# Expert FFN rework: split float32r first layer, bf16-split output bias, and a software-pipelined expert loop with operand preparation moved to the vector engine

A Trainium2 kernel in raw Bass, reviewed for correctness before it was run.

## The reference

~~~python
import numpy as np
import jax
import jax.numpy as jnp
def _softmax(x, axis=-1):
    return jax.nn.softmax(x, axis=axis)
def _gelu(x):
    return jax.nn.gelu(x, approximate=True)
def _silu(x):
    return jax.nn.silu(x)
def _sigmoid(x):
    return jax.nn.sigmoid(x)
def _layernorm(x, axis=-1, eps=1e-05):
    m = jnp.mean(x, axis=axis, keepdims=True)
    v = jnp.var(x, axis=axis, keepdims=True)
    return (x - m) / jnp.sqrt(v + eps)
def _scatter_add(tgt, idx, src, axis=0):
    return tgt.at[idx].add(src)
def _segment_sum(src, seg, n):
    return jax.ops.segment_sum(src, seg, n)
kernel_name = 'mk_prb_d1_jaxref_r8_ff5d57'
def setup_inputs(seed: int=0):
    np.random.seed(seed)
    _w = jnp.asarray
    def _L0_attn_setup():
        import jax, jax.numpy as jnp
        import numpy as np
        N_HEAD = 16
        N_EMBD = 128
        CHUNK = 64
        ROPE_BASE = 10000.0
        def _rope_tables(head_dim, chunk_size, dtype):
            inv_freq = 1.0 / ROPE_BASE ** (jnp.arange(0, head_dim, 2, dtype=jnp.float32) / head_dim)
            t = jnp.arange(chunk_size, dtype=jnp.float32)
            freqs = jnp.outer(t, inv_freq)
            return (jnp.cos(freqs).astype(dtype), jnp.sin(freqs).astype(dtype))
        def _apply_rope(x, cos, sin):
            d = x.shape[-1] // 2
            x1, x2 = (x[..., :d], x[..., d:])
            c = cos[None, None, :, None, :]
            s = sin[None, None, :, None, :]
            return jnp.concatenate([x1 * c + x2 * s, -x1 * s + x2 * c], axis=-1)
        key = jax.random.key(seed)
        k1, k2, k3 = jax.random.split(key, 3)
        B, T, C = (4, 512, N_EMBD)
        x = jax.random.normal(k1, (B, T, C), dtype=jnp.float32)
        w_attn = jax.random.normal(k2, (3 * C, C), dtype=jnp.float32) / np.sqrt(C)
        w_proj = jax.random.normal(k3, (C, C), dtype=jnp.float32) / np.sqrt(C)
        return {'x': x, 'w_attn': w_attn, 'w_proj': w_proj}
    _L0_attn_in = _L0_attn_setup()
    def _L0_ffn_setup():
        import jax, jax.numpy as jnp
        import numpy as np
        from jax import lax
        D = 128
        E = 8
        F = 512
        TOP_K = 2
        key = jax.random.key(seed)
        ks = jax.random.split(key, 8)
        s = 0.02
        return {'x': jax.random.normal(ks[0], (4, 256, D), dtype=jnp.float32), 'gate_w': jax.random.normal(ks[1], (D, E), dtype=jnp.float32) * s, 'gate_b': jnp.zeros((E,), dtype=jnp.float32), 'w1': jax.random.normal(ks[2], (E, D, F), dtype=jnp.float32) * s, 'b1': jnp.zeros((E, F), dtype=jnp.float32), 'w2': jax.random.normal(ks[3], (E, F, D), dtype=jnp.float32) * s, 'b2': jnp.zeros((E, D), dtype=jnp.float32)}
    _L0_ffn_in = _L0_ffn_setup()
    _d = {'L0_attn_x': _L0_attn_in['x'], 'L0_attn_w_attn': _L0_attn_in['w_attn'], 'L0_attn_w_proj': _L0_attn_in['w_proj'], 'L0_ffn_gate_w': _L0_ffn_in['gate_w'], 'L0_ffn_gate_b': _L0_ffn_in['gate_b'], 'L0_ffn_w1': _L0_ffn_in['w1'], 'L0_ffn_b1': _L0_ffn_in['b1'], 'L0_ffn_w2': _L0_ffn_in['w2'], 'L0_ffn_b2': _L0_ffn_in['b2']}
    _x0 = _d['L0_attn_x']
    _d['L0_attn_x'] = jax.random.normal(jax.random.fold_in(jax.random.key(seed), 1), (2, 2048, 128), dtype=_x0.dtype)
    del _x0
    return _d
def reference(L0_attn_x, L0_attn_w_attn, L0_attn_w_proj, L0_ffn_gate_w, L0_ffn_gate_b, L0_ffn_w1, L0_ffn_b1, L0_ffn_w2, L0_ffn_b2):
    def _L0_attn_ref(x, w_attn, w_proj):
        import jax, jax.numpy as jnp
        import numpy as np
        N_HEAD = 16
        N_EMBD = 128
        CHUNK = 64
        ROPE_BASE = 10000.0
        def _rope_tables(head_dim, chunk_size, dtype):
            inv_freq = 1.0 / ROPE_BASE ** (jnp.arange(0, head_dim, 2, dtype=jnp.float32) / head_dim)
            t = jnp.arange(chunk_size, dtype=jnp.float32)
            freqs = jnp.outer(t, inv_freq)
            return (jnp.cos(freqs).astype(dtype), jnp.sin(freqs).astype(dtype))
        def _apply_rope(x, cos, sin):
            d = x.shape[-1] // 2
            x1, x2 = (x[..., :d], x[..., d:])
            c = cos[None, None, :, None, :]
            s = sin[None, None, :, None, :]
            return jnp.concatenate([x1 * c + x2 * s, -x1 * s + x2 * c], axis=-1)
        B, T, C = x.shape
        H, cs = (N_HEAD, CHUNK)
        d = C // H
        nc = T // cs
        qkv = jnp.einsum('btc,fc->btf', x, w_attn)
        q, k, v = jnp.split(qkv, 3, axis=2)
        q = q.reshape(B, nc, cs, H, d)
        k = k.reshape(B, nc, cs, H, d)
        v = v.reshape(B, nc, cs, H, d)
        cos, sin = _rope_tables(d, cs, x.dtype)
        q = _apply_rope(q, cos, sin)
        k = _apply_rope(k, cos, sin)
        scale = 1.0 / np.sqrt(d)
        scores = jnp.einsum('bnqhd,bnkhd->bnhqk', q, k) * scale
        p = jax.nn.softmax(scores, axis=-1)
        y = jnp.einsum('bnhqk,bnkhd->bnqhd', p, v)
        y = y.reshape(B, T, C)
        return jnp.einsum('btc,oc->bto', y, w_proj)
    def _L0_ffn_ref(x, gate_w, gate_b, w1, b1, w2, b2):
        import jax, jax.numpy as jnp
        import numpy as np
        from jax import lax
        D = 128
        E = 8
        F = 512
        TOP_K = 2
        B, S, _ = x.shape
        flat = x.reshape(-1, D)
        T = flat.shape[0]
        logits = flat @ gate_w + gate_b
        topv, topi = lax.top_k(logits, TOP_K)
        topw = jax.nn.softmax(topv.astype(jnp.float32), axis=-1).astype(x.dtype)
        routing = jnp.zeros_like(logits).at[jnp.arange(T)[:, None], topi].set(topw)
        def body(acc, params):
            W1e, b1e, W2e, b2e, we = params
            h = jax.nn.gelu(flat @ W1e + b1e, approximate=False)
            out = h @ W2e + b2e
            return (acc + out * we[:, None], None)
        init = jnp.zeros_like(flat)
        final, _ = lax.scan(body, init, (w1, b1, w2, b2, routing.T))
        return final.reshape(B, S, D)
    x = L0_attn_x
    xn = _layernorm(x, axis=-1)
    x = x + _L0_attn_ref(xn, L0_attn_w_attn, L0_attn_w_proj) + _L0_ffn_ref(xn, L0_ffn_gate_w, L0_ffn_gate_b, L0_ffn_w1, L0_ffn_b1, L0_ffn_w2, L0_ffn_b2)
    return x
_drawn_inputs = setup_inputs
def setup_inputs(seed=0):
    import zlib
    import numpy as np
    out = dict(_drawn_inputs(seed))
    spreads = {'L0_ffn_gate_b': (0.0, 0.1), 'L0_ffn_b1': (0.0, 0.492), 'L0_ffn_b2': (0.0, 0.1)}
    factors = {}
    for name, (base, spread) in spreads.items():
        noise = np.random.default_rng([zlib.crc32(name.encode()), seed]).standard_normal(out[name].shape)
        drawn = base * np.exp(spread * noise) if base else spread * noise
        out[name] = jnp.asarray(drawn.astype(out[name].dtype))
    for name, factor in factors.items():
        out[name] = (out[name] * factor).astype(out[name].dtype)
    return out
~~~

## The kernel before

This version passed the check below.

~~~python
from contextlib import ExitStack
import numpy as np
import concourse.bass as bass
from concourse import mybir
F32 = mybir.dt.float32
BF16 = mybir.dt.bfloat16
ALU = mybir.AluOpType
ACT = mybir.ActivationFunctionType
AX = mybir.AxisListType
P = 128
C = 128
H = 16
D = C // H
CHUNK = 64
PAIRS = H // 2
SLOTS = CHUNK // D
E = 8
F = 512
FK = F // P
EPS = 1e-5
ROPE_BASE = 10000.0
SCALE = float(D) ** -0.5
GROUPS = 4
C_ID, C_COS, C_SIN, C_REV, C_END = 0, P, P + D, P + 2 * D, P + 2 * D + E
def constants():
    out = np.zeros((P, C_END), np.float32)
    out[:, C_ID:C_ID + P] = np.eye(P, dtype=np.float32)
    freq = (1.0 / ROPE_BASE ** (np.arange(0, D, 2, dtype=np.float32) / D)).astype(np.float32)
    angle = np.outer(np.arange(P) % CHUNK, freq).astype(np.float32)
    out[:, C_COS:C_COS + D] = np.concatenate([np.cos(angle), np.cos(angle)], 1)
    out[:, C_SIN:C_SIN + D] = np.concatenate([np.sin(angle), -np.sin(angle)], 1)
    out[:, C_REV:C_REV + E] = np.arange(E, 0, -1)
    return out
def build(nc, x, w_attn, w_proj, gate_w, gate_b, w1, b1, w2, b2, const, out):
    N = x.shape[0] * x.shape[1]
    T = N // P
    GT = T // GROUPS
    BLK = 512
    NB = N // BLK
    BT = BLK // P
    x_v = x.rearrange("b s c -> (b s) c").rearrange("(t p) c -> p t c", p=P)
    out_v = out.rearrange("b s c -> (b s) c").rearrange("(t p) c -> p t c", p=P)
    wa_v = w_attn.rearrange("(g f) c -> f g c", f=P)
    w2_v = w2.rearrange("e (k f) d -> e f k d", f=P)
    b1_v = b1.rearrange("e (k f) -> (e k) f", f=P)
    with ExitStack() as ctx:
        def sb(name, shape, dt=F32):
            return ctx.enter_context(nc.sbuf_tensor(name, shape, dt))
        def two(name, shape, dt=F32):
            return [sb(f"{name}{i}", shape, dt) for i in range(2)]
        def ps(name, shape, dt=F32):
            return ctx.enter_context(nc.psum_tensor(name, shape, dt))
        def sem(name):
            return ctx.enter_context(nc.semaphore(name))
        cst = sb("cst", [P, C_END])
        ident = cst[:, C_ID:C_ID + P]
        ident16 = sb("ident16", [P, P], BF16)
        acc = sb("acc", [P, T, C])
        xnT = sb("xnT", [C, T, P])
        xn = two("xn", [P, GT, C])
        sq = two("sq", [P, GT, C])
        stat = sb("stat", [P, 8, T])
        wa = sb("wa", [P, 3, C])
        wp = sb("wp", [P, C])
        wqkT = sb("wqkT", [C, 2 * C])
        wvT = sb("wvT", [C, C])
        wpT = sb("wpT", [C, C])
        gw = sb("gw", [C, E])
        gb = sb("gb", [P, E])
        lg = sb("lg", [P, T, E])
        lg2 = sb("lg2", [P, T, E])
        hot1 = sb("hot1", [P, T, E])
        hot2 = sb("hot2", [P, T, E])
        tmp = sb("tmp", [P, T, E])
        rt = sb("rt", [P, T, E])
        top = sb("top", [P, 8, T])
        xq = two("xq", [C, P])
        xv = two("xv", [C, P])
        qk = two("qk", [P, 2 * H, 2, D // 2])
        ra = two("ra", [P, 2 * H, 2, D // 2])
        rb = two("rb", [P, 2 * H, 2, D // 2])
        rot = two("rot", [P, 2 * C])
        res = sb("res", [P, 2, 2 * C])
        part = two("part", [P, 3, 2, H, D], BF16)
        pack = two("pack", [P, 2, H, SLOTS, D], BF16)
        qT = two("qT", [P, PAIRS, P], BF16)
        kbd = two("kbd", [P, PAIRS, 2, 2, CHUNK], BF16)
        mx = two("mx", [P, H])
        pr = two("pr", [P, 2, H // 2, CHUNK])
        prT = two("prT", [P, PAIRS, P])
        vbd = two("vbd", [P, 2, PAIRS, 32])
        osb = two("osb", [P, 2 * P])
        den = two("den", [P, PAIRS, 2])
        yn = two("yn", [P, H, D])
        yT = two("yT", [C, P])
        w1s = two("w1s", [C, F])
        w2s = two("w2s", [P, FK, C])
        b1n = sb("b1n", [E * FK, P])
        b1s = sb("b1s", [P, FK])
        b1T = sb("b1T", [P, E * FK])
        b2row = sb("b2row", [1, E, C])
        ones = sb("ones", [1, P])
        hT = two("hT", [P, FK, BLK])
        psQ = ps("psQ", [P, 512])
        psQT = ps("psQT", [P, PAIRS, P], BF16)
        psKT = ps("psKT", [P, PAIRS, P], BF16)
        psS = ps("psS", [P, 2, 512])
        psPT = ps("psPT", [P, 2, 512])
        psY = ps("psY", [P, 512])
        s_const = sem("s_const")
        s_x = [sem(f"s_x{g}") for g in range(GROUPS)]
        s_wa, s_wp, s_gate, s_bias = sem("s_wa"), sem("s_wp"), sem("s_gate"), sem("s_bias")
        s_ident16, s_zero = sem("s_ident16"), sem("s_zero")
        s_wT, s_wTsb = sem("s_wT"), sem("s_wTsb")
        s_dve = sem("s_dve")
        cuts = [sem(f"cut{i}") for i in range(4)]
        centred, squared, vared, rooted, normed = (
            sem("centred"), sem("squared"), sem("vared"), sem("rooted"), sem("normed"))
        turned, xnT_ready, logits_done = sem("turned"), sem("xnT_ready"), sem("logits_done")
        s_gap, s_gapexp, s_routed = sem("s_gap"), sem("s_gapexp"), sem("s_routed")
        xq_ready, xv_ready = sem("xq_ready"), sem("xv_ready")
        qk_done, v_done, qk_out, v_out = sem("qk_done"), sem("v_done"), sem("qk_out"), sem("v_out")
        roped, rot_ready, parted, packed = sem("roped"), sem("rot_ready"), sem("parted"), sem("packed")
        qT_done, kT_done, qT_out, kT_out = sem("qT_done"), sem("kT_done"), sem("qT_out"), sem("kT_out")
        scored, maxed, shifted, exped = sem("scored"), sem("maxed"), sem("shifted"), sem("exped")
        prT_done, prT_out0, prT_out1 = sem("prT_done"), sem("prT_out0"), sem("prT_out1")
        pv_done, o_out, yn_done, inverted, y_norm = (
            sem("pv_done"), sem("o_out"), sem("yn_done"), sem("inverted"), sem("y_norm"))
        yT_done, yT_out, proj_done, attended = (
            sem("yT_done"), sem("yT_out"), sem("proj_done"), sem("attended"))
        s_w1 = [sem(f"s_w1{i}") for i in range(2)]
        s_w2 = [sem(f"s_w2{i}") for i in range(2)]
        h_done, h_act, o_done, o_added = (
            sem("h_done"), sem("h_act"), sem("o_done"), sem("o_added"))
        s_b1s = sem("s_b1s")
        s_out = sem("s_out")
        LAST = 5
        def steps(engine, step):
            first, end = LAST + 1, T - 2
            for s in range(first):
                step(s, s % 2)
            with engine.Fori(first, end - 1, 2) as s:
                step(s, 0)
                step(s + 1, 1)
            for s in range(end, T + LAST):
                step(s, s % 2)
        def live(s, lag):
            return not isinstance(s, int) or 0 <= s - lag < T
        def need(engine, semaphore, value):
            if not isinstance(value, int) or value > 0:
                engine.wait_ge(semaphore, value)
        def need_alone(engine, semaphore, value):
            if not isinstance(value, int) or value > 0:
                engine.wait_ge(s_const, 16)
                engine.wait_ge(semaphore, value)
        block = ctx.enter_context(nc.Block())
        @block.sync
        def _(sp):
            sp.dma_start(cst[:], const).then_inc(s_const, 16)
            for g in range(GROUPS):
                sp.dma_start(acc[:, g * GT:(g + 1) * GT, :], x_v[:, g * GT:(g + 1) * GT, :]).then_inc(s_x[g], 16)
                if g == 0:
                    sp.dma_start(gw[:], gate_w).then_inc(s_gate, 16)
                    sp.dma_start(gb[:], gate_b.partition_broadcast(P)).then_inc(s_gate, 16)
                    sp.dma_start(wa[:], wa_v).then_inc(s_wa, 16)
                    sp.dma_start(wp[:], w_proj).then_inc(s_wp, 16)
            sp.dma_start(b1n[:], b1_v).then_inc(s_bias, 16)
            sp.dma_start(b2row[:], b2.rearrange("(o e) d -> o e d", o=1)).then_inc(s_bias, 16)
            for e in range(2):
                sp.dma_start(w1s[e][:], w1[e]).then_inc(s_w1[e], 16)
                sp.dma_start(w2s[e][:], w2_v[e]).then_inc(s_w2[e], 16)
            with sp.Fori(2, E - 1, 2) as e:
                for u in range(2):
                    sp.wait_ge(o_done, (e + u - 1) * NB + 2)
                    sp.dma_start(w1s[u][:], w1[e + u]).then_inc(s_w1[u], 16)
                    sp.dma_start(w2s[u][:], w2_v[e + u]).then_inc(s_w2[u], 16)
            sp.wait_ge(o_added, E * NB + 2)
            sp.dma_start(out_v, acc[:]).then_inc(s_out, 16)
            sp.wait_ge(s_out, 16)
        @block.tensor
        def _(pe):
            pe.wait_ge(s_const, 16)
            pe.wait_ge(s_wa, 16)
            for g in range(3):
                pe.transpose(psQ[:, g * P:(g + 1) * P], wa[:, g, :], ident)
            pe.wait_ge(s_wp, 16)
            pe.transpose(psQ[:, 3 * P:4 * P], wp[:], ident).then_inc(s_wT, 1)
            pe.wait_ge(s_bias, 32)
            pe.transpose(psPT[:, 0, 0:E * FK], b1n[:], ident[0:E * FK, 0:E * FK]).then_inc(s_wT, 1)
            pe.wait_ge(s_gate, 32)
            for g in range(GROUPS):
                pe.wait_ge(normed, g + 1)
                for j in range(GT):
                    if j % 4 == 0 and g > 0:
                        pe.wait_ge(xnT_ready, 2 * (g - 1) + j // 4 + 1)
                    ins = pe.transpose(psS[:, j // 4, (j % 4) * P:(j % 4 + 1) * P], xn[g % 2][:, j, :], ident)
                    if j % 4 == 3:
                        ins.then_inc(turned, 1)
                for j in range(GT):
                    if j % 4 == 0:
                        pe.wait_ge(xnT_ready, 2 * g + j // 4 + 1)
                    t = g * GT + j
                    ins = pe.matmul(psY[:, t * E:(t + 1) * E], xnT[:, t, :], gw[:], start=True, stop=True)
            ins.then_inc(logits_done, 1)
            def step(s, u):
                if live(s, 3):
                    t, w = s - 3, (u + 1) % 2
                    need(pe, qT_out, t + 1)
                    need(pe, kT_out, t + 1)
                    for h in range(2):
                        need(pe, shifted, 2 * t + h - 1)
                        for p in range(h * PAIRS // 2, (h + 1) * PAIRS // 2):
                            for c in range(2):
                                r = slice(c * CHUNK, (c + 1) * CHUNK)
                                col = (p % 4) * P
                                ins = pe.matmul(psS[r, h, col:col + P], qT[w][:, p, r],
                                                kbd[w][:, p, c, :, :], start=True, stop=True)
                        ins.then_inc(scored, 1)
                if live(s, 0):
                    need(pe, xq_ready, s + 1)
                    need(pe, qk_out, s)
                    need(pe, v_out, s - 3)
                    if isinstance(s, int) and s == 0:
                        pe.wait_ge(s_wTsb, 5)
                    pe.matmul(psQ[:, 0:2 * C], xq[u][:], wqkT[:], start=True, stop=True).then_inc(qk_done, 1)
                if live(s, 3):
                    t, w = s - 3, (u + 1) % 2
                    need(pe, xv_ready, t + 1)
                    if not live(s, 0):
                        need(pe, qk_out, T)
                        need(pe, v_out, t)
                    for c in range(2):
                        for h2 in range(2):
                            wv = wvT[:].rearrange("c (p h d) -> c p h d", h=2, d=D)[:, :, h2, :]
                            col = 2 * C + c * CHUNK
                            ins = pe.matmul(psQ[h2 * CHUNK:(h2 + 1) * CHUNK, col:col + CHUNK],
                                            xv[w][:, c * CHUNK:(c + 1) * CHUNK], wv, start=True, stop=True)
                    ins.then_inc(v_done, 1)
                if live(s, 5):
                    t, w = s - 5, (u + 1) % 2
                    need(pe, o_out, t + 1)
                    for q in range(2):
                        ins = pe.transpose(psY[:, q * P:(q + 1) * P], osb[w][:, q * P:(q + 1) * P], ident)
                    ins.then_inc(yn_done, 1)
                if live(s, 4):
                    t, w = s - 4, u
                    for h in range(2):
                        need(pe, exped, 2 * t + h + 1)
                        need(pe, (prT_out0, prT_out1)[h], t)
                        for p in range(4):
                            ins = pe.transpose(psPT[:, h, p * P:(p + 1) * P],
                                               pr[w][:, h, 2 * p:2 * p + 2, :], ident)
                        ins.then_inc(prT_done, 1)
                if live(s, 5):
                    t, w = s - 5, (u + 1) % 2
                    need(pe, y_norm, t + 1)
                    pe.transpose(psY[:, 2 * P:3 * P], yn[w][:].rearrange("p h d -> p (h d)"), ident).then_inc(yT_done, 1)
                if live(s, 2):
                    t, w = s - 2, u
                    need(pe, packed, t + 1)
                    need(pe, qT_out, t)
                    for p in range(PAIRS):
                        ins = pe.transpose(psQT[:, p, :], pack[w][:, 0, 2 * p:2 * p + 2, :, :], ident16[:])
                    ins.then_inc(qT_done, 1)
                if live(s, 5):
                    t, w = s - 5, (u + 1) % 2
                    need(pe, yT_out, t + 1)
                    pe.matmul(psY[:, 3 * P:4 * P], yT[w][:], wpT[:], start=True, stop=True).then_inc(proj_done, 1)
                if live(s, 2):
                    t, w = s - 2, u
                    need(pe, kT_out, t)
                    for p in range(PAIRS):
                        ins = pe.transpose(psKT[:, p, :], pack[w][:, 1, 2 * p:2 * p + 2, :, :], ident16[:])
                    ins.then_inc(kT_done, 1)
                if live(s, 4):
                    t, w = s - 4, u
                    need(pe, prT_out0, t + 1)
                    need(pe, prT_out1, t + 1)
                    need(pe, v_out, t + 1)
                    need(pe, attended, t)
                    for p in range(PAIRS):
                        for c in range(2):
                            col = (p // 4) * P + c * CHUNK
                            ins = pe.matmul(psY[32 * (p % 4):32 * (p % 4) + 32, col:col + CHUNK],
                                            vbd[w][:, c, p, :], prT[w][:, p, c * CHUNK:(c + 1) * CHUNK],
                                            start=True, stop=True, tile_position=(0, 32 * (p % 4)))
                    ins.then_inc(pv_done, 1)
            steps(pe, step)
            def expert_block(e, u, b, ub):
                n = e * NB + b
                pe.wait_ge(s_w1[u], (e - u) * 8 + 16)
                pe.wait_ge(s_w2[u], (e - u) * 8 + 16)
                for k in range(FK):
                    pe.wait_ge(h_act, n * FK + k - 1 + 2)
                    pe.matmul(psS[:, k % 2, :], w1s[u][:, k * P:(k + 1) * P],
                              xnT[:, bass.ts(b, BT), :], start=True, stop=True).then_inc(h_done, 1)
                pe.wait_ge(h_act, n * FK + FK + 2)
                pe.wait_ge(o_added, n - 1 + 2)
                for j in range(BT):
                    for k in range(FK):
                        pe.matmul(psPT[:, ub, j * P:(j + 1) * P], hT[ub][:, k, j * P:(j + 1) * P],
                                  w2s[u][:, k, :], start=(k == 0), stop=False)
                    ins = pe.matmul(psPT[:, ub, j * P:(j + 1) * P], ones[:], b2row[:, e, :],
                                    start=False, stop=True)
                ins.then_inc(o_done, 1)
                return ins
            pe.wait_ge(attended, T)
            pe.wait_ge(s_bias, 32)
            pe.wait_ge(s_zero, 1)
            with pe.Fori(0, E - 1, 2) as e:
                for u in range(2):
                    with pe.Fori(0, NB - 1, 2) as b:
                        expert_block(e + u, u, b, 0)
                        expert_block(e + u, u, b + 1, 1)
        @block.scalar
        def _(act):
            act.wait_ge(s_wT, 1)
            act.activation(wqkT[:], psQ[:, 0:2 * C], ACT.Copy).then_inc(s_wTsb, 1)
            act.activation(wvT[:], psQ[:, 2 * C:3 * C], ACT.Copy, scale=1.0).then_inc(s_wTsb, 1)
            act.activation(wpT[:], psQ[:, 3 * C:4 * C], ACT.Copy).then_inc(s_wTsb, 1)
            act.wait_ge(s_const, 16)
            act.activation(ident16[:], ident, ACT.Copy).then_inc(s_wTsb, 1)
            act.sem_inc(h_act, 2)
            act.sem_inc(o_added, 2)
            act.sem_inc(o_done, 2)
            act.wait_ge(s_wT, 2)
            act.activation(b1T[:], psPT[:, 0, 0:E * FK], ACT.Copy).then_inc(s_wTsb, 1)
            for g in range(GROUPS):
                act.wait_ge(centred, g + 1)
                if g >= 2:
                    act.wait_ge(vared, g - 1)
                act.activation(sq[g % 2][:], xn[g % 2][:], ACT.Square).then_inc(squared, 1)
                act.wait_ge(vared, g + 1)
                act.activation(stat[:, 3, g * GT:(g + 1) * GT], stat[:, 2, g * GT:(g + 1) * GT],
                               ACT.Sqrt).then_inc(rooted, 1)
                for b in range(2):
                    act.wait_ge(turned, 2 * g + b + 1)
                    act.activation(xnT[:, g * GT + 4 * b:g * GT + 4 * b + 4, :], psS[:, b, :],
                                   ACT.Copy).then_inc(xnT_ready, 1)
            act.wait_ge(s_gap, 1)
            act.activation(top[:, 3, :], top[:, 2, :], ACT.Exp).then_inc(s_gapexp, 1)
            def exp_half(t, w, h):
                need(act, shifted, 2 * t + h + 1)
                act.activation(pr[w][:, h, :, :], pr[w][:, h, :, :], ACT.Exp, scale=SCALE).then_inc(exped, 1)
            def step(s, u):
                if live(s, 3):
                    exp_half(s - 3, (u + 1) % 2, 0)
                if live(s, 0):
                    need(act, qk_done, s + 1)
                    need(act, v_done, s - 2)
                    need(act, roped, s - 1)
                    act.activation(qk[u][:].rearrange("p h a d -> p (h a d)"), psQ[:, 0:2 * C],
                                   ACT.Copy).then_inc(qk_out, 1)
                if live(s, 3):
                    t, w = s - 3, (u + 1) % 2
                    need(act, v_done, t + 1)
                    need(act, pv_done, t - 1)
                    for h2 in range(2):
                        r = slice(h2 * CHUNK, (h2 + 1) * CHUNK)
                        src = psQ[r, 2 * C:3 * C].rearrange("k (c p d) -> k c p d", c=2, d=D)
                        ins = act.activation(vbd[w][r, :, :, h2 * D:(h2 + 1) * D], src, ACT.Copy)
                    ins.then_inc(v_out, 1)
                if live(s, 4):
                    t, w = s - 4, u
                    need(act, prT_done, 2 * t + 1)
                    need(act, pv_done, t - 1)
                    act.activation(prT[w][:, 0:4, :], psPT[:, 0, :], ACT.Copy).then_inc(prT_out0, 1)
                if live(s, 3):
                    exp_half(s - 3, (u + 1) % 2, 1)
                if live(s, 2):
                    t, w = s - 2, u
                    need(act, kT_done, t + 1)
                    need(act, scored, 2 * (t - 1))
                    for h2 in range(2):
                        r = slice(h2 * CHUNK, (h2 + 1) * CHUNK)
                        src = psKT[r, :, :].rearrange("r p (c k) -> r p c k", c=2)
                        ins = act.activation(kbd[w][r, :, :, h2, :], src, ACT.Copy)
                    ins.then_inc(kT_out, 1)
                if live(s, 4):
                    t, w = s - 4, u
                    need(act, pv_done, t + 1)
                    need(act, yn_done, t - 1)
                    act.activation(osb[w][:], psY[:, 0:2 * P], ACT.Copy).then_inc(o_out, 1)
            act.wait_ge(s_zero, 1)
            steps(act, step)
            act.wait_ge(s_bias, 32)
            def gelu_block(n, ub, e):
                act.wait_ge(o_done, n - 1 + 2)
                for k in range(FK):
                    need(act, h_done, n * FK + k + 1)
                    act.activation(hT[ub][:, k, :], psS[:, k % 2, :], ACT.Gelu,
                                   bias=b1s[:, k:k + 1]).then_inc(h_act, 1)
            with act.Fori(0, E) as e:
                act.wait_ge(h_act, e * NB * FK + 2)
                act.activation(b1s[:], b1T[:, bass.ts(e, FK)], ACT.Copy).then_inc(s_b1s, 1)
                act.wait_ge(s_b1s, e + 1)
                with act.Fori(0, NB - 1, 2) as b:
                    gelu_block(e * NB + b, 0, e)
                    gelu_block(e * NB + b + 1, 1, e)
        @block.vector
        def _(dve):
            chain = [0]
            def link(ins):
                chain[0] += 1
                ins.then_inc(s_dve, 1)
                dve.wait_ge(s_dve, chain[0])
            for b in range(2):
                link(dve.memset(kbd[b][:], 0.0))
                link(dve.memset(vbd[b][:], 0.0))
                link(dve.memset(vbd[b][0:CHUNK, :, :, 2 * D], 1.0))
                link(dve.memset(vbd[b][CHUNK:P, :, :, 2 * D + 1], 1.0))
            dve.memset(ones[:], 1.0).then_inc(s_zero, 1)
            def wide(v):
                return v.unsqueeze(2).broadcast_to([P, GT, C])
            for g in range(GROUPS):
                r = slice(g * GT, (g + 1) * GT)
                dve.wait_ge(s_x[g], 16)
                link(dve.tensor_reduce(stat[:, 0, r], acc[:, r, :], AX.X, ALU.add))
                link(dve.tensor_scalar(stat[:, 1, r], stat[:, 0, r], 1.0 / C, None, ALU.mult))
                if g >= 2:
                    dve.wait_ge(turned, 2 * (g - 1))
                dve.tensor_tensor(xn[g % 2][:], acc[:, r, :], wide(stat[:, 1, r]), ALU.subtract).then_inc(centred, 1)
                dve.wait_ge(squared, g + 1)
                link(dve.tensor_reduce(stat[:, 4, r], sq[g % 2][:], AX.X, ALU.add))
                dve.tensor_scalar(stat[:, 2, r], stat[:, 4, r], 1.0 / C, EPS, ALU.mult, ALU.add).then_inc(vared, 1)
                dve.wait_ge(rooted, g + 1)
                link(dve.reciprocal(stat[:, 5, r], stat[:, 3, r]))
                link(dve.tensor_tensor(stat[:, 6, r], stat[:, 5, r], stat[:, 5, r], ALU.mult))
                link(dve.tensor_tensor(stat[:, 7, r], stat[:, 6, r], stat[:, 2, r], ALU.mult))
                link(dve.tensor_scalar(stat[:, 6, r], stat[:, 7, r], -0.5, 1.5, ALU.mult, ALU.add))
                link(dve.tensor_tensor(stat[:, 7, r], stat[:, 6, r], stat[:, 5, r], ALU.mult))
                dve.tensor_tensor(xn[g % 2][:], xn[g % 2][:], wide(stat[:, 7, r]), ALU.mult).then_inc(normed, 1)
            def per_expert(v):
                return v.unsqueeze(2).broadcast_to([P, T, E])
            rev = cst[:, C_REV:C_REV + E].unsqueeze(1).broadcast_to([P, T, E])
            bias = gb[:].unsqueeze(1).broadcast_to([P, T, E])
            dve.wait_ge(logits_done, 1)
            link(dve.tensor_tensor(lg[:], psY[:, 0:T * E].rearrange("p (t e) -> p t e", e=E), bias, ALU.add))
            def pick(values, largest, hot):
                link(dve.tensor_reduce(largest, values, AX.X, ALU.max))
                link(dve.tensor_tensor(tmp[:], values, per_expert(largest), ALU.is_equal))
                link(dve.tensor_tensor(tmp[:], tmp[:], rev, ALU.mult))
                link(dve.tensor_reduce(top[:, 7, :], tmp[:], AX.X, ALU.max))
                link(dve.tensor_tensor(hot, tmp[:], per_expert(top[:, 7, :]), ALU.is_equal))
            pick(lg[:], top[:, 0, :], hot1[:])
            link(dve.scalar_tensor_tensor(out=lg2[:], in0=hot1[:], scalar=-3e38, in1=lg[:], op0=ALU.mult, op1=ALU.add))
            pick(lg2[:], top[:, 1, :], hot2[:])
            dve.tensor_tensor(top[:, 2, :], top[:, 1, :], top[:, 0, :], ALU.subtract).then_inc(s_gap, 1)
            dve.wait_ge(s_gapexp, 1)
            link(dve.tensor_scalar(top[:, 4, :], top[:, 3, :], 1.0, None, ALU.add))
            link(dve.reciprocal(top[:, 5, :], top[:, 4, :]))
            link(dve.tensor_tensor(top[:, 6, :], top[:, 5, :], top[:, 3, :], ALU.mult))
            link(dve.tensor_tensor(rt[:], hot1[:], per_expert(top[:, 5, :]), ALU.mult))
            link(dve.tensor_tensor(tmp[:], hot2[:], per_expert(top[:, 6, :]), ALU.mult))
            link(dve.tensor_tensor(rt[:], rt[:], tmp[:], ALU.add))
            def stage_q(t, w):
                need(dve, qk_done, t - 1)
                dve.tensor_copy(xq[w][:], xnT[:, bass.ds(t, 1), :].rearrange("c a p -> c (a p)")
                                if not isinstance(t, int) else xnT[:, t, :]).then_inc(xq_ready, 1)
            def stage_v(t, w):
                need(dve, v_done, t - 1)
                dve.tensor_copy(xv[w][:], xnT[:, bass.ds(t, 1), :].rearrange("c a p -> c (a p)")
                                if not isinstance(t, int) else xnT[:, t, :]).then_inc(xv_ready, 1)
            def largest(t, w, h):
                need(dve, scored, 2 * t + h + 1)
                need(dve, shifted, 2 * (t - 1))
                dve.tensor_reduce(mx[w][:, h * 8:(h + 1) * 8], psS[:, h, :].rearrange("p (h k) -> p h k", k=CHUNK),
                                  AX.X, ALU.max).then_inc(maxed, 1)
            def shift(t, w, h):
                need(dve, maxed, 2 * t + h + 1)
                need(dve, prT_done, 2 * (t - 2) + h + 1)
                dve.tensor_tensor(pr[w][:, h, :, :], psS[:, h, :].rearrange("p (h k) -> p h k", k=CHUNK),
                                  mx[w][:, h * 8:(h + 1) * 8].unsqueeze(2).broadcast_to([P, 8, CHUNK]),
                                  ALU.subtract).then_inc(shifted, 1)
            def step(s, u):
                if live(s, 3):
                    t, w = s - 3, (u + 1) % 2
                    largest(t, w, 0)
                    shift(t, w, 0)
                    largest(t, w, 1)
                if live(s, 5):
                    t, w = s - 5, (u + 1) % 2
                    need(dve, yn_done, t + 1)
                    need(dve, y_norm, t - 1)
                    o = psY[:, 0:2 * P].rearrange("p (a b) -> p a b", b=32)
                    dve.reciprocal(den[w][:], o[:, :, 2 * D:2 * D + 2]).then_inc(inverted, 1)
                    need(dve, inverted, t + 1)
                    need(dve, yT_done, t - 1)
                    dve.tensor_tensor(yn[w][:].rearrange("p (a b) d -> p a b d", b=2),
                                      o[:, :, 0:2 * D].rearrange("p a (b d) -> p a b d", b=2),
                                      den[w][:].unsqueeze(3).broadcast_to([P, PAIRS, 2, D]),
                                      ALU.mult).then_inc(y_norm, 1)
                if live(s, 3):
                    shift(s - 3, (u + 1) % 2, 1)
                if live(s, 5):
                    t, w = s - 5, (u + 1) % 2
                    need(dve, yT_done, t + 1)
                    need(dve, proj_done, t - 1)
                    dve.tensor_copy(yT[w][:], psY[:, 2 * P:3 * P]).then_inc(yT_out, 1)
                if live(s, 4):
                    t, w = s - 4, u
                    need(dve, prT_done, 2 * t + 2)
                    need(dve, pv_done, t - 1)
                    dve.tensor_copy(prT[w][:, 4:8, :], psPT[:, 1, :].rearrange("p (a b) -> p a b", a=4)).then_inc(prT_out1, 1)
                if live(s, 5):
                    t = s - 5
                    need(dve, proj_done, t + 1)
                    a = acc[:, bass.ds(t, 1), :].rearrange("p a c -> p (a c)") if not isinstance(t, int) else acc[:, t, :]
                    dve.tensor_tensor(a, a, psY[:, 3 * P:4 * P], ALU.add).then_inc(attended, 1)
                if live(s, 2):
                    t, w = s - 2, u
                    need(dve, qT_done, t + 1)
                    need(dve, scored, 2 * (t - 1))
                    dve.tensor_copy(qT[w][:], psQT[:]).then_inc(qT_out, 1)
                if live(s, 0):
                    need(dve, qk_out, s + 1)
                    need(dve, rot_ready, s - 1)
                    cos = cst[:, C_COS:C_COS + D].rearrange("p (a d) -> p a d", a=2)
                    sin = cst[:, C_SIN:C_SIN + D].rearrange("p (a d) -> p a d", a=2)
                    dve.tensor_tensor(ra[u][:], qk[u][:], cos.unsqueeze(1).broadcast_to([P, 2 * H, 2, D // 2]), ALU.mult)
                    for a in range(2):
                        ins = dve.tensor_tensor(rb[u][:, :, a, :], qk[u][:, :, 1 - a, :],
                                                sin[:, a, :].unsqueeze(1).broadcast_to([P, 2 * H, D // 2]), ALU.mult)
                    ins.then_inc(roped, 1)
                if live(s, 1):
                    t, w = s - 1, (u + 1) % 2
                    need(dve, parted, t + 1)
                    need(dve, kT_done, t - 1)
                    for i, n in enumerate((3, 3, 2)):
                        dve.tensor_copy(pack[w][:, 0, :, 3 * i:3 * i + n, :],
                                        part[w][:, i, 0, :, :].unsqueeze(2).broadcast_to([P, H, n, D]))
                        ins = dve.tensor_copy(pack[w][:, 1, :, 3 * i:3 * i + n, :],
                                              part[w][:, 0:n, 1, :, :].rearrange("p i h d -> p h i d"))
                    ins.then_inc(packed, 1)
                if live(s, -1):
                    stage_q(s + 1, (u + 1) % 2)
                if live(s, 2):
                    stage_v(s - 2, u)
            stage_q(0, 0)
            steps(dve, step)
            def add_block(n, b, ub, e):
                dve.wait_ge(o_done, n + 1 + 2)
                for j in range(BT):
                    t = b * BT + j
                    a = acc[:, bass.ds(t, 1), :].rearrange("p a c -> p (a c)")
                    ins = dve.scalar_tensor_tensor(out=a, in0=psPT[:, ub, j * P:(j + 1) * P],
                                                   scalar=rt[:, bass.ds(t, 1), bass.ds(e, 1)].rearrange("p a c -> p (a c)"),
                                                   in1=a, op0=ALU.mult, op1=ALU.add)
                ins.then_inc(o_added, 1)
            dve.wait_ge(attended, T)
            with dve.Fori(0, E) as e:
                with dve.Fori(0, NB - 1, 2) as b:
                    add_block(e * NB + b, b, 0, e)
                    add_block(e * NB + b + 1, b + 1, 1, e)
        @block.gpsimd
        def _(pool):
            def flat(v):
                return v.rearrange("p h a d -> p (h a d)")
            def step(s, u):
                if live(s, 1):
                    t, w = s - 1, (u + 1) % 2
                    parts = [part[w][:, i, :, :, :].rearrange("p q h d -> p (q h d)") for i in range(3)]
                    need(pool, roped, t + 1)
                    need(pool, packed, t - 1)
                    pool.tensor_tensor(rot[w][:], flat(ra[w][:]), flat(rb[w][:]), ALU.add).then_inc(rot_ready, 1)
                    need_alone(pool, rot_ready, t + 1)
                    pool.tensor_copy(parts[0], rot[w][:]).then_inc(cuts[0], 1)
                    need(pool, cuts[0], t + 1)
                    pool.tensor_tensor(res[:, 0, :], rot[w][:], parts[0], ALU.subtract).then_inc(cuts[1], 1)
                    need_alone(pool, cuts[1], t + 1)
                    pool.tensor_copy(parts[1], res[:, 0, :]).then_inc(cuts[2], 1)
                    need(pool, cuts[2], t + 1)
                    pool.tensor_tensor(res[:, 1, :], res[:, 0, :], parts[1], ALU.subtract).then_inc(cuts[3], 1)
                    need_alone(pool, cuts[3], t + 1)
                    pool.tensor_copy(parts[2], res[:, 1, :]).then_inc(parted, 1)
            steps(pool, step)
_INS = ['L0_attn_x', 'L0_attn_w_attn', 'L0_attn_w_proj', 'L0_ffn_gate_w', 'L0_ffn_gate_b', 'L0_ffn_w1',
        'L0_ffn_b1', 'L0_ffn_w2', 'L0_ffn_b2']
def kernel(**inputs):
    import numpy as _np
    import concourse.bacc as _bacc
    from concourse import mybir as _mybir
    from concourse.bass_utils import run_bass_kernel_spmd as _run
    nc = _bacc.Bacc("TRN2", target_bir_lowering=False, num_devices=1)
    arrays, args = {}, []
    given = {name: _np.ascontiguousarray(inputs[name]) for name in _INS}
    given["const"] = constants()
    for name, a in given.items():
        arrays[f"in_{name}_dram"] = a
        args.append(nc.dram_tensor(f"in_{name}_dram", a.shape, _mybir.dt.from_np(a.dtype), kind="ExternalInput").ap())
    shape = given["L0_attn_x"].shape
    args.append(nc.dram_tensor("out_0_dram", shape, _mybir.dt.float32, kind="ExternalOutput").ap())
    build(nc, *args)
    r = _run(nc, [arrays], core_ids=[0])
    return r.results[0]["out_0_dram"]
~~~

## The change

The first expert matmul is replaced by three float32r matmuls over high and low parts of `w1` and of the normalised tokens, which keeps near-fp32 accuracy at lower TensorE cost. The output bias is cut into three bf16 rows, so that one K=3 bf16 matmul adds it. On TensorE the loop is skewed so that the hidden layer of block b+1 is issued before the output layer of block b, hiding the Gelu latency. VectorE prepares each expert's split weights and bias one expert ahead, and the `w1` prefetch is released as soon as the split is done.

~~~diff
--- before.py
+++ after.py
@@ -2,8 +2,9 @@
 import numpy as np
 import concourse.bass as bass
 from concourse import mybir
 F32 = mybir.dt.float32
+F32R = mybir.dt.float32r
 BF16 = mybir.dt.bfloat16
 ALU = mybir.AluOpType
 ACT = mybir.ActivationFunctionType
 AX = mybir.AxisListType
@@ -95,12 +96,19 @@
         yT = two("yT", [C, P])
         w1s = two("w1s", [C, F])
         w2s = two("w2s", [P, FK, C])
         b1n = sb("b1n", [E * FK, P])
-        b1s = sb("b1s", [P, FK])
+        b1s = two("b1s", [P, FK])
         b1T = sb("b1T", [P, E * FK])
         b2row = sb("b2row", [1, E, C])
-        ones = sb("ones", [1, P])
+        b2a = sb("b2a", [1, 2, E * C])
+        b2cut = sb("b2cut", [1, 3, E * C], BF16)
+        b2p = sb("b2p", [3, E, C], BF16)
+        ones3 = sb("ones3", [3, P], BF16)
+        w1h = two("w1h", [C, F], F32R)
+        w1l = two("w1l", [C, F], F32R)
+        xh = sb("xh", [C, T, P], F32R)
+        xl = sb("xl", [C, T, P], F32R)
         hT = two("hT", [P, FK, BLK])
         psQ = ps("psQ", [P, 512])
         psQT = ps("psQT", [P, PAIRS, P], BF16)
         psKT = ps("psKT", [P, PAIRS, P], BF16)
@@ -131,9 +139,11 @@
         s_w1 = [sem(f"s_w1{i}") for i in range(2)]
         s_w2 = [sem(f"s_w2{i}") for i in range(2)]
         h_done, h_act, o_done, o_added = (
             sem("h_done"), sem("h_act"), sem("o_done"), sem("o_added"))
-        s_b1s = sem("s_b1s")
+        s_w1h, s_xh = sem("s_w1h"), sem("s_xh")
+        s_b1s, s_b2cut, s_b2p, s_w1cut, s_xcut = (
+            sem("s_b1s"), sem("s_b2cut"), sem("s_b2p"), sem("s_w1cut"), sem("s_xcut"))
         s_out = sem("s_out")
         LAST = 5
         def steps(engine, step):
             first, end = LAST + 1, T - 2
@@ -168,12 +178,16 @@
             sp.dma_start(b2row[:], b2.rearrange("(o e) d -> o e d", o=1)).then_inc(s_bias, 16)
             for e in range(2):
                 sp.dma_start(w1s[e][:], w1[e]).then_inc(s_w1[e], 16)
                 sp.dma_start(w2s[e][:], w2_v[e]).then_inc(s_w2[e], 16)
+            sp.wait_ge(s_b2cut, 5)
+            sp.dma_start(b2p[:].rearrange("k e d -> k (e d)"),
+                         b2cut[:]).then_inc(s_b2p, 16)
             with sp.Fori(2, E - 1, 2) as e:
                 for u in range(2):
+                    sp.wait_ge(s_w1cut, e + u - 1)
+                    sp.dma_start(w1s[u][:], w1[e + u]).then_inc(s_w1[u], 16)
                     sp.wait_ge(o_done, (e + u - 1) * NB + 2)
-                    sp.dma_start(w1s[u][:], w1[e + u]).then_inc(s_w1[u], 16)
                     sp.dma_start(w2s[u][:], w2_v[e + u]).then_inc(s_w2[u], 16)
             sp.wait_ge(o_added, E * NB + 2)
             sp.dma_start(out_v, acc[:]).then_inc(s_out, 16)
             sp.wait_ge(s_out, 16)
@@ -285,34 +299,45 @@
                                             vbd[w][:, c, p, :], prT[w][:, p, c * CHUNK:(c + 1) * CHUNK],
                                             start=True, stop=True, tile_position=(0, 32 * (p % 4)))
                     ins.then_inc(pv_done, 1)
             steps(pe, step)
-            def expert_block(e, u, b, ub):
+            def hidden(e, u, b):
                 n = e * NB + b
-                pe.wait_ge(s_w1[u], (e - u) * 8 + 16)
-                pe.wait_ge(s_w2[u], (e - u) * 8 + 16)
+                tok = bass.ts(b, BT)
+                pe.wait_ge(s_w1cut, e + 1)
+                pe.wait_ge(s_xcut, b + 1)
                 for k in range(FK):
                     pe.wait_ge(h_act, n * FK + k - 1 + 2)
-                    pe.matmul(psS[:, k % 2, :], w1s[u][:, k * P:(k + 1) * P],
-                              xnT[:, bass.ts(b, BT), :], start=True, stop=True).then_inc(h_done, 1)
+                    wh, wl = w1h[u][:, k * P:(k + 1) * P], w1l[u][:, k * P:(k + 1) * P]
+                    pe.matmul(psS[:, k % 2, :], wh, xl[:, tok, :], start=True, stop=False)
+                    pe.matmul(psS[:, k % 2, :], wh, xh[:, tok, :], start=False, stop=False)
+                    pe.matmul(psS[:, k % 2, :], wl, xh[:, tok, :], start=False, stop=True).then_inc(h_done, 1)
+            def rows(e, u, b, ub):
+                n = e * NB + b
+                pe.wait_ge(s_w2[u], (e - u) * 8 + 16)
                 pe.wait_ge(h_act, n * FK + FK + 2)
                 pe.wait_ge(o_added, n - 1 + 2)
                 for j in range(BT):
                     for k in range(FK):
                         pe.matmul(psPT[:, ub, j * P:(j + 1) * P], hT[ub][:, k, j * P:(j + 1) * P],
                                   w2s[u][:, k, :], start=(k == 0), stop=False)
-                    ins = pe.matmul(psPT[:, ub, j * P:(j + 1) * P], ones[:], b2row[:, e, :],
+                    ins = pe.matmul(psPT[:, ub, j * P:(j + 1) * P], ones3[:], b2p[:, e, :],
                                     start=False, stop=True)
                 ins.then_inc(o_done, 1)
-                return ins
             pe.wait_ge(attended, T)
-            pe.wait_ge(s_bias, 32)
+            pe.wait_ge(s_b2p, 16)
             pe.wait_ge(s_zero, 1)
             with pe.Fori(0, E - 1, 2) as e:
                 for u in range(2):
-                    with pe.Fori(0, NB - 1, 2) as b:
-                        expert_block(e + u, u, b, 0)
-                        expert_block(e + u, u, b + 1, 1)
+                    hidden(e + u, u, 0)
+                    with pe.Fori(1, NB - 2, 2) as b:
+                        hidden(e + u, u, b)
+                        rows(e + u, u, b - 1, 0)
+                        hidden(e + u, u, b + 1)
+                        rows(e + u, u, b, 1)
+                    hidden(e + u, u, NB - 1)
+                    rows(e + u, u, NB - 2, 0)
+                    rows(e + u, u, NB - 1, 1)
         @block.scalar
         def _(act):
             act.wait_ge(s_wT, 1)
             act.activation(wqkT[:], psQ[:, 0:2 * C], ACT.Copy).then_inc(s_wTsb, 1)
@@ -382,22 +407,20 @@
                     need(act, yn_done, t - 1)
                     act.activation(osb[w][:], psY[:, 0:2 * P], ACT.Copy).then_inc(o_out, 1)
             act.wait_ge(s_zero, 1)
             steps(act, step)
-            act.wait_ge(s_bias, 32)
-            def gelu_block(n, ub, e):
+            def gelu_block(n, ub, e, ue):
                 act.wait_ge(o_done, n - 1 + 2)
+                act.wait_ge(s_b1s, e + 1)
                 for k in range(FK):
                     need(act, h_done, n * FK + k + 1)
                     act.activation(hT[ub][:, k, :], psS[:, k % 2, :], ACT.Gelu,
-                                   bias=b1s[:, k:k + 1]).then_inc(h_act, 1)
-            with act.Fori(0, E) as e:
-                act.wait_ge(h_act, e * NB * FK + 2)
-                act.activation(b1s[:], b1T[:, bass.ts(e, FK)], ACT.Copy).then_inc(s_b1s, 1)
-                act.wait_ge(s_b1s, e + 1)
-                with act.Fori(0, NB - 1, 2) as b:
-                    gelu_block(e * NB + b, 0, e)
-                    gelu_block(e * NB + b + 1, 1, e)
+                                   bias=b1s[ue][:, k:k + 1]).then_inc(h_act, 1)
+            with act.Fori(0, E - 1, 2) as e:
+                for u in range(2):
+                    with act.Fori(0, NB - 1, 2) as b:
+                        gelu_block((e + u) * NB + b, 0, e + u, u)
+                        gelu_block((e + u) * NB + b + 1, 1, e + u, u)
         @block.vector
         def _(dve):
             chain = [0]
             def link(ins):
@@ -408,9 +431,9 @@
                 link(dve.memset(kbd[b][:], 0.0))
                 link(dve.memset(vbd[b][:], 0.0))
                 link(dve.memset(vbd[b][0:CHUNK, :, :, 2 * D], 1.0))
                 link(dve.memset(vbd[b][CHUNK:P, :, :, 2 * D + 1], 1.0))
-            dve.memset(ones[:], 1.0).then_inc(s_zero, 1)
+            dve.memset(ones3[:], 1.0).then_inc(s_zero, 1)
             def wide(v):
                 return v.unsqueeze(2).broadcast_to([P, GT, C])
             for g in range(GROUPS):
                 r = slice(g * GT, (g + 1) * GT)
@@ -546,10 +569,33 @@
                     ins = dve.scalar_tensor_tensor(out=a, in0=psPT[:, ub, j * P:(j + 1) * P],
                                                    scalar=rt[:, bass.ds(t, 1), bass.ds(e, 1)].rearrange("p a c -> p (a c)"),
                                                    in1=a, op0=ALU.mult, op1=ALU.add)
                 ins.then_inc(o_added, 1)
-            dve.wait_ge(attended, T)
-            with dve.Fori(0, E) as e:
+            def cut_expert(e, u):
+                dve.wait_ge(s_w1[u], (e - u) * 8 + 16)
+                need(dve, h_done, (e - 1) * NB * FK)
+                dve.tensor_copy(w1h[u][:], w1s[u][:]).then_inc(s_w1h, 1)
+                dve.wait_ge(s_w1h, e + 1)
+                dve.tensor_tensor(w1l[u][:], w1s[u][:], w1h[u][:].bitcast(F32), ALU.subtract).then_inc(s_w1cut, 1)
+                need(dve, h_act, (e - 1) * NB * FK + 2)
+                dve.tensor_copy(b1s[u][:], b1T[:, bass.ts(e, FK)]).then_inc(s_b1s, 1)
+            def cut_tokens(b):
+                tok = slice(b * BT, (b + 1) * BT)
+                dve.tensor_copy(xh[:, tok, :], xnT[:, tok, :]).then_inc(s_xh, 1)
+                dve.wait_ge(s_xh, b + 1)
+                dve.tensor_tensor(xl[:, tok, :], xnT[:, tok, :], xh[:, tok, :].bitcast(F32),
+                                  ALU.subtract).then_inc(s_xcut, 1)
+            cut_expert(0, 0)
+            for b in range(NB):
+                cut_tokens(b)
+            cut_expert(1, 1)
+            with dve.Fori(0, E - 3, 2) as e:
+                for u in range(2):
+                    with dve.Fori(0, NB - 1, 2) as b:
+                        add_block((e + u) * NB + b, b, 0, e + u)
+                        add_block((e + u) * NB + b + 1, b + 1, 1, e + u)
+                    cut_expert(e + u + 2, u)
+            for e in range(E - 2, E):
                 with dve.Fori(0, NB - 1, 2) as b:
                     add_block(e * NB + b, b, 0, e)
                     add_block(e * NB + b + 1, b + 1, 1, e)
         @block.gpsimd
@@ -572,8 +618,19 @@
                     need(pool, cuts[2], t + 1)
                     pool.tensor_tensor(res[:, 1, :], res[:, 0, :], parts[1], ALU.subtract).then_inc(cuts[3], 1)
                     need_alone(pool, cuts[3], t + 1)
                     pool.tensor_copy(parts[2], res[:, 1, :]).then_inc(parted, 1)
+            row = b2row[:].rearrange("o e d -> o (e d)")
+            pool.wait_ge(s_bias, 32)
+            pool.tensor_copy(b2cut[:, 0, :], row).then_inc(s_b2cut, 1)
+            pool.wait_ge(s_b2cut, 1)
+            pool.tensor_tensor(b2a[:, 0, :], row, b2cut[:, 0, :], ALU.subtract).then_inc(s_b2cut, 1)
+            pool.wait_ge(s_b2cut, 2)
+            pool.tensor_copy(b2cut[:, 1, :], b2a[:, 0, :]).then_inc(s_b2cut, 1)
+            pool.wait_ge(s_b2cut, 3)
+            pool.tensor_tensor(b2a[:, 1, :], b2a[:, 0, :], b2cut[:, 1, :], ALU.subtract).then_inc(s_b2cut, 1)
+            pool.wait_ge(s_b2cut, 4)
+            pool.tensor_copy(b2cut[:, 2, :], b2a[:, 1, :]).then_inc(s_b2cut, 1)
             steps(pool, step)
 _INS = ['L0_attn_x', 'L0_attn_w_attn', 'L0_attn_w_proj', 'L0_ffn_gate_w', 'L0_ffn_gate_b', 'L0_ffn_w1',
         'L0_ffn_b1', 'L0_ffn_w2', 'L0_ffn_b2']
 def kernel(**inputs):
~~~

## The check

The check is the build for the chip, then a run in the instruction-level simulator with its race detector on. The run must end, and the outputs must be finite and agree with the reference within bounds. The ways it can end:

A. it passes
B. a data race: two accesses to the same memory (SBUF, PSUM or DRAM) that nothing orders, a PSUM bank conflict among them
C. a semaphore race: a wait that different increments can meet, or an increment or clear that is not ordered with a wait and can change what the wait sees
D. deadlock or hang: instructions wait on each other for ever, whether the build finds the cycle, the simulator stops, or the run times out
E. NaN or inf turns up in an output or on the way
F. wrong values: finite, but they differ from the reference by more than the check allows
G. a read of memory that was never written or still holds another tile's data, or an access out of bounds
H. the build refuses the kernel: no space, an operand or instruction that the hardware rules do not allow, or a check of the builder such as low-precision accumulation
I. the chip stops the program with an error

## The review, before the run

T = 32, NB = 8, BT = 4, FK = 4, E = 8.

**Loop trips.** TensorE `Fori(1, NB - 2, 2)` gives b = 1, 3, 5. With the peeled ends, `hidden` and `rows` each cover 0..7 once, and `ub` equals block parity, matching `gelu_block` and `add_block`. VectorE `Fori(0, E - 3, 2)` gives e = 0, 2, 4, so it adds experts 0..5 and cuts 2..7. The static tail adds 6 and 7.

**psS.** For g = 4n + k, `hidden` waits for g - 1 Gelus, so Gelu g - 2, the last reader of that bank, is done. `h_done` rides on the third matmul. The three-matmul group fills a bank with one `start=True`.

**hT and psPT.** `gelu_block` waits `o_done >= n - 1 + 2`, so rows n-2 has finished with `hT[ub]`. `rows` waits `o_added >= n - 1 + 2`, so add n-2 has drained `psPT[:, ub]`.

**Deadlock under the skew.** `hidden(b)` at k = 2 needs the first Gelu of block b, which needs rows b-2. The order `hidden(b-1)`, `rows(b-2)`, `hidden(b)` issues it in time. Across an expert boundary, rows 6 and 7 precede the next `hidden`. VectorE runs add(k-1), cut(k+1), add(k). cut(k+1) needs only hidden and Gelu of experts up to k-1, plus the DMA of `w1[k+1]`. SP issues that DMA after cut(k-1) and rows of expert k-2, so no cycle forms.

**w1s, w1h, w1l, b1s.** SP waits `s_w1cut >= e + u - 1`, which is cut(e+u-2) finished; the copy's read is covered by the `s_w1h` wait. `s_w1[u]` must reach `(e - u) * 8 + 16`: 16, 32, 48, 64 for successive experts in a slot, with no two DMAs in flight on it. Rewriting `w1h[u]` waits for `(e - 1) * NB * FK` hidden steps, which covers expert e-2. `b1s[u]` waits on the same count of Gelus plus the preset 2. cut(1) waits only for `h_act >= 2`, which `act.sem_inc(h_act, 2)` supplies.

**Dropped `dve.wait_ge(attended, T)`.** `add_block` first touches `acc` after `o_done`, and TensorE keeps `pe.wait_ge(attended, T)`, so the order survives transitively. Later passes over the same `acc` rows are ordered through `o_added` and `o_done`.

**xh, xl, b1T.** `xnT` was complete before `logits_done`, which VectorE waits for. `s_xh` orders the copy before the subtraction, and `s_xcut` releases TensorE. ACT writes `b1T` before the `squared` increments that VectorE waits for.

**b2 path.** Five Pool steps are chained by `s_b2cut` 1..4. SP waits for 5 and TensorE waits `s_b2p >= 16`. Both operands of the K=3 matmul are bf16 and three cuts hold about 24 bits. fp32 and bf16 matmuls share one group, which is legal because PSUM accumulates fp32.

**Numerics.** The dropped `wl*xl` term is second order. Both float32r operands are written in that dtype by VectorE, and the remainder is taken from the rounded value via `.bitcast(F32)`. Gating still uses the fp32 `xnT`.

**Space.** Summing all tensors gives about 209,984 B per partition (205 KiB). `xh`/`xl` add 32 KiB, `w1h`/`w1l` 8 KiB, and the b2 staging 16 KiB. The Trainium skill's SBUF page leaves about 208 KiB on trn2 after the descriptor scratch, so it fits by about 3 KB. PSUM stays at eight banks.

**Least trusted place.** `sp.dma_start(b2p[:].rearrange("k e d -> k (e d)"), b2cut[:])` pairs [3, 1024] with [1, 3, 1024]. Element order and count agree, and each side takes its partitions from dim 0, as the Trainium skill's DMA page requires. A builder insisting on identical shapes would refuse it; one that ignores unit dims accepts it, and the flattened destination fits that rule. The small SBUF margin is the second build risk.

Chances: A 78%, B 3%, C 2%, D 3%, E 1%, F 3%, G 1%, H 8%, I 1%.

Forecast: A.

## The result

The version passed the check.

## Which parts matter

Each of these was run through the same check:

- the change without its part at lines 550 to 576 (from `dve.wait_ge(attended, T)`) of the kernel before: deadlocked ("DeadlockException: Deadlock detected! / simulate(): machine quiescent with 5 timeline(s) still parked — deadlock: /   core 0 I-1105: parked on SemWait { wait: SyncWait { sync_type: semaphore, id: 171, ant_name: Some("s_b2p"), wait_mode: sem_ge_imm, wait_value: Some(16), wait_reg: None }, receive_overhead_ns: 12 }")

## Why

With E = 8, NB = 8, FK = 4 and T = 32, the change adds two preparation paths: VectorE cuts `w1` and the tokens and copies `b1`, and Pool cuts `b2`. TensorE consumes the cuts, and ACT reads the `b1` copy as the Gelu bias.

**The left-out part.** By line numbers it holds VectorE's `cut_expert`, `cut_tokens` and new loops, and also Pool's five `s_b2cut` steps, which the change inserts ahead of `steps(pool, step)`. Without it, nothing raises `s_b2cut`.
- In code order SP reaches `sp.wait_ge(s_b2cut, 5)` after its first loads and before the `b2p` DMA.
- TensorE reaches `pe.wait_ge(s_b2p, 16)` after `steps(pe, step)`.

TensorE therefore waits for SP's DMA, and SP waits for increments that no longer exist. The message's `s_b2p`, `wait_value: Some(16)` matches the only wait on that semaphore. The message ties this stop to Pool's half. VectorE's half went with it, so its necessity is read from the code: `pe.wait_ge(s_w1cut, e + 1)` would have no producer either (not run).

**Cuts among the adds.** VectorE's order is cut 0, the tokens, cut 1, add 0, cut 2, add 1, and so on. Cut k thus precedes add k-1. `hidden` for expert k needs cut k, and `rows` for expert k feeds add k. Had cut k come after add k, `hidden(k)` would wait for the cut, the cut would sit behind the add, and the add would wait for `rows(k)`: a closed cycle (not run).

**Reuse of w1h, w1l and b1s.** `need(dve, h_done, (e - 1) * NB * FK)` requires every hidden step up to expert e-2, the last user of that slot. Add e-2 also precedes this cut, and its `o_done` wait already implies those hidden steps and Gelus. This wait and the `h_act` wait in front of the `b1s` copy therefore state an order that exists anyway.

**Reuse of w1s.** SP's `sp.wait_ge(s_w1cut, e + u - 1)` reads 1 for expert 2, which is cut 0 finished. One lower would let the DMA overwrite `w1s[0]` before cut 0 has finished reading it (not run).

**The skew.** `hidden` and `rows` each cover blocks 0 to 7 once, since the inner loop runs b = 1, 3, 5. `hT[ub]` is guarded by `act.wait_ge(o_done, n - 1 + 2)`, and `psPT[:, ub]` by `pe.wait_ge(o_added, n - 1 + 2)`. The preset of 2 on all three counters is unchanged. Each psS bank is refilled only after g - 1 Gelus, so its previous reader, Gelu g - 2, has finished.

**The dropped `attended` wait.** The first add waits for `o_done` to reach 3. Two of those are preset, so one real `rows` must finish, and TensorE starts the experts only after `pe.wait_ge(attended, T)`. The cuts that now run earlier write only buffers that attention never touches.

**b1T.** ACT's copy is the fifth `s_wTsb` increment. TensorE waits for 5 before its first QK matmul, and VectorE then waits on `qk_done`.

**Numbers.** `w1l` and `xl` are taken from the rounded high part through `.bitcast(F32)`, so they hold what that rounding removed, as far as float32r can. Of the four products, only `wl` times `xl` is dropped. `start=True` stands only on the first of the three products; on the second as well, it would on a chip discard the `xl` term (not run).

**Space.** The SBUF tensors sum to 209,984 bytes per partition, against the about 208 KiB that the skill's SBUF page leaves on trn2. The build accepted them.

The evidence does not settle how large the numerical error is, which of the added waits are needed, or what each half of the left-out part would do alone.

## On a chip

The pass leaves open whether float32r products and VectorE's rounding to float32r give the same accuracy on silicon as in the simulator; nothing shown speaks to that. The psS and psPT hand-offs are kept apart by bank through semaphores in the code, as the Trainium skill's PSUM page requires to avoid collisions.

## The review in hindsight

The forecast was right. The deciding step was "VectorE runs add(k-1), cut(k+1), add(k)", checked against SP's DMA order. It showed that no expert's cut waits on TensorE work that itself waits for that cut, and so ruled out the likeliest hang.

The count of 209,984 bytes is exact, and the build took it. The place named as least trusted, the `b2p` DMA with shapes [3, 1024] and [1, 3, 1024], was accepted by the build. The b2 chain was traced from Pool through SP to TensorE, which is the chain that the left-out part broke.

One argument was weaker than it needed to be: "ACT writes `b1T` before the `squared` increments that VectorE waits for." This rests on one ACT instruction finishing before a later one signals. The code holds an explicit chain instead: `b1T` raises `s_wTsb` to 5, TensorE waits for 5, and VectorE waits on `qk_done`. The conclusion is the same.

## What to carry to other kernels

When operand preparation moves to another engine, find the producer of every new semaphore wait and follow the chain through the DMA queue. Here, leaving the producers out parked TensorE on `s_b2p`, two steps away from the missing increments. When preparation is interleaved with consumption on one engine, write the order out by index and check that each preparation precedes the consumer step that depends on it. Count SBUF to the byte when adding split copies, because the skill's SBUF page leaves less than the full partition.
